# A change to a kernel

A Trainium2 kernel in Tile for eight cores. Each change is traced through the code before it is run; then its result is given, and at the end why.

## The inputs

From the reference program:

~~~python
kernel_name = 'mk_seq_preln_d1_jaxref_r8_dd4255'
~~~

The reference program's inputs, by name, type and shape, before any split over the cores:

~~~text
L0_attn_x: bfloat16 [2, 1024, 128]
L0_attn_nu_log: bfloat16 [64]
L0_attn_theta_log: bfloat16 [64]
L0_attn_gamma_log: bfloat16 [64]
L0_attn_B_re: bfloat16 [64, 128]
L0_attn_B_im: bfloat16 [64, 128]
L0_attn_C_re: bfloat16 [128, 64]
L0_attn_C_im: bfloat16 [128, 64]
L0_attn_D: bfloat16 [128, 128]
L0_ffn_Wr1: bfloat16 [128, 32]
L0_ffn_br1: bfloat16 [32]
L0_ffn_Wr2: bfloat16 [32, 8]
L0_ffn_br2: bfloat16 [8]
L0_ffn_Ws1: bfloat16 [128, 512]
L0_ffn_bs1: bfloat16 [512]
L0_ffn_Ws2: bfloat16 [512, 128]
L0_ffn_bs2: bfloat16 [128]
L0_ffn_We1: bfloat16 [8, 128, 512]
L0_ffn_be1: bfloat16 [8, 512]
L0_ffn_We2: bfloat16 [8, 512, 128]
L0_ffn_be2: bfloat16 [8, 128]
~~~

## The kernel

This version passes the check below.

~~~python
import math
import concourse.bass as bass
import concourse.tile as tile
from concourse import mybir
from concourse.libnrt import (
    PhysicalAddress,
    get_dma_mask_from_physical,
    logical_to_physical_core_id,
)
F32 = mybir.dt.float32
BF16 = mybir.dt.bfloat16
I32 = mybir.dt.int32
U32 = mybir.dt.uint32
AF = mybir.ActivationFunctionType
OP = mybir.AluOpType
ET = mybir.EngineType
N_ARMS = 512
CHUNK = 256
LN_EPS = 1e-5
def input_shard_spec():
    return {"L0_attn_x": ("core_a", ("core_b", "hbm"), None)}
def _phys(arm, rank):
    base = arm.logical - arm.logical % 8
    node = int(arm) // 128
    lg = base + rank
    return logical_to_physical_core_id(lg % 128, node & 1, trn_type="TRN2")
def _route(arm, rank):
    dst = PhysicalAddress.from_phys(_phys(arm, rank))
    mask = get_dma_mask_from_physical(arm.pa.phys % 128, dst.phys)
    return dst, mask
def _lowest(mask, n):
    out = 0
    for e in range(16):
        if mask >> e & 1 and n:
            out |= 1 << e
            n -= 1
    return out
def kernel(tc: tile.TileContext, ins: dict, outs: list) -> None:
    nc = tc.nc
    I = {k.replace("L0_attn_", "").replace("L0_ffn_", "f_"): v for k, v in ins.items()}
    out = outs[0]
    sb = tc.sbuf_pool(name="sb", bufs=1)
    ps = tc.psum_pool(name="ps", bufs=1)
    with sb as pool, ps as pp, nc.allow_low_precision(reason="bf16 activations"), \
            nc.allow_non_contiguous_dma(reason="small params"):
        _body(tc, nc, I, out, pool, pp)
def _body(tc, nc, I, out, pool, pp):
    groups = [list(range(8))]
    recv = pool.tile([128, 8, 2, 128], BF16, name="recv")
    gin = pool.tile([128, 6], BF16, name="gin")
    order = {ET.PE, ET.Activation, ET.DVE, ET.Pool, ET.SP}
    with tc.manual_schedule(engines=order):
        _work(tc, nc, I, out, pool, pp, recv, gin, groups)
def _work(tc, nc, I, out, pool, pp, recv, gin, groups):
    V, S, G, T, SP = nc.vector, nc.scalar, nc.gpsimd, nc.tensor, nc.sync
    E = 9
    def sbt(shape, dt, name):
        return pool.tile(shape, dt, name=name)
    def pst(shape, dt, tag):
        return pp.tile(shape, dt, name=tag, tag=tag, bufs={"A": 4, "B": 3, "D": 1}[tag])
    def spin(n):
        t = pst([128, 128], F32, "D")
        for _ in range(n):
            T.matmul(t[:], dz[:], dz[:], start=True, stop=True)
    lam = sbt([128, 3], BF16, "lam")
    x_sb = sbt([128, 2, 128], BF16, "x_sb")
    bcat = sbt([128, 128], BF16, "bcat")
    ccat = sbt([128, 128], BF16, "ccat")
    d_sb = sbt([128, 128], BF16, "d_sb")
    w1 = sbt([128, E, 512], BF16, "w1")
    w1t = sbt([128, E, 512], BF16, "w1t")
    w2 = sbt([128, E, 4, 128], BF16, "w2")
    wr1 = sbt([128, 32], BF16, "wr1")
    wr1t = sbt([128, 128], BF16, "wr1t")
    wr2 = sbt([128, 8], BF16, "wr2")
    b2 = sbt([128, 128], BF16, "b2")
    def dup(v):
        a = v[:]
        return bass.AP(a.tensor, a.offset, [[0, 2], [1, 64], [1, 1]])
    def row(v):
        return v[:].rearrange("(o i) -> o i", o=1)
    V.memset(wr1t[:], 0.0)
    V.memset(wr2[:], 0.0)
    G.dma_start(out=bcat[64:128, :], in_=I["B_im"][:, :])
    SP.dma_start(out=x_sb[:], in_=I["x"][0].rearrange("(h p) f -> p h f", p=128))
    SP.dma_start(out=lam[:, 0:1], in_=dup(I["theta_log"]))
    SP.dma_start(out=bcat[0:64, :], in_=I["B_re"][:, :])
    SP.dma_start(out=lam[:, 1:2], in_=dup(I["nu_log"]))
    SP.dma_start(out=lam[:, 2:3], in_=dup(I["gamma_log"]))
    sched1 = (1, 2, 3, 0, 4, 5, 6, 7, 8)
    def load_w1(e, n=1):
        if e:
            SP.dma_start(out=w1[:, e:e + n, :], in_=I["f_We1"][e - 1:e - 1 + n].rearrange("e c i -> c e i"))
        else:
            SP.dma_start(out=w1[:, 0, :], in_=I["f_Ws1"][:, :])
    def load_w2(e, n=1):
        if e:
            SP.dma_start(out=w2[:, e:e + n],
                         in_=I["f_We2"][e - 1:e - 1 + n].rearrange("e (p b) c -> p e b c", b=4))
        else:
            SP.dma_start(out=w2[:, 0], in_=I["f_Ws2"].rearrange("(p b) c -> p b c", b=4))
    load_w1(1, 2)
    SP.dma_start(out=ccat[:, 0:64], in_=I["C_re"][:, :])
    SP.dma_start(out=ccat[:, 64:128], in_=I["C_im"][:, :])
    SP.dma_start(out=d_sb[:], in_=I["D"][:, :])
    load_w1(3, 2)
    load_w1(0)
    SP.dma_start(out=wr1[:], in_=I["f_Wr1"][:, :])
    SP.dma_start(out=wr1t[127:128, 0:32], in_=row(I["f_br1"]))
    SP.dma_start(out=w1t[127:128, 1:9, :], in_=I["f_be1"][:, :].rearrange("(o e) i -> o e i", o=1))
    SP.dma_start(out=w1t[127:128, 0, :], in_=row(I["f_bs1"]))
    SP.dma_start(out=wr2[0:32, :], in_=I["f_Wr2"][:, :])
    SP.dma_start(out=wr2[32:33, :], in_=row(I["f_br2"]))
    load_w1(5, 2)
    load_w1(7, 2)
    load_w2(1, 2)
    load_w2(3, 2)
    load_w2(0)
    load_w2(5, 2)
    load_w2(7, 2)
    iq = sbt([128, 256], BF16, "iq")
    ident = iq[:, 0:128]
    proj = sbt([128, 128], BF16, "proj")
    cst = sbt([128, 8], F32, "cst")
    sg = sbt([128, 2], F32, "sg")
    zx = sbt([128, 256], BF16, "zx")
    r1 = sbt([128, 256], BF16, "r1")
    wgt = sbt([128, 2, 128], BF16, "wgt")
    stat = sbt([128, 2, 9], F32, "stat")
    stat2 = sbt([128, 2, 9], F32, "stat2")
    warm = sbt([128, 1], F32, "warm")
    dz = sbt([128, 128], BF16, "dz")
    ones = sbt([128, 128], BF16, "ones")
    V.memset(dz[:], 0.0)
    V.memset(cst[:, 0:1], math.pi / 2)
    S.activation(warm[:], cst[:, 0:1], AF.Silu)
    V.memset(iq[:], 0.0)
    V.memset(ones[:], 1.0)
    V.memset(cst[:, 1:2], math.e)
    V.memset(cst[:, 2:3], math.exp(-1.0))
    V.memset(cst[:, 3:5], -0.5)
    V.memset(cst[:, 5:6], 256.0)
    V.memset(cst[:, 6:7], 0.0)
    V.memset(sg[:], -1.0)
    V.memset(sg[0:64, 0:1], 1.0)
    for st in (stat, stat2):
        V.memset(st[:, :, 6:9], 0.0)
        V.memset(st[:, :, 8:9], 128 * LN_EPS)
    V.memset(proj[:], 0.0)
    V.memset(gin[:], 0.0)
    def fill(dst, ncol, base, val):
        G.affine_select(out=dst, in_=dst, pattern=[[-1, ncol]], compare_op=OP.not_equal,
                        fill=val, base=base, channel_multiplier=1)
    tpos = sbt([128, 256], F32, "tpos")
    for arm in tc.SwitchCoreId([ET.Pool], n=N_ARMS):
        G.iota(tpos[:], pattern=[[1, 256]], base=CHUNK * (arm.logical % 4), channel_multiplier=0,
               allow_small_or_imprecise_dtypes=True)
    fill(ident, 128, 0, 1.0)
    fill(iq[:, 128:192], 64, -64, 1.0)
    fill(iq[:, 192:256], 64, 0, -1.0)
    fill(proj[:], 128, 0, 1.0)
    G.affine_select(out=proj[:], in_=proj[:], pattern=[[0, 128]], compare_op=OP.not_equal,
                    fill=-1.0, base=-127, channel_multiplier=1)
    tsc = sbt([128, 256], F32, "tsc")
    V.tensor_scalar(out=tsc[:], in0=tpos[:], scalar1=1.0 / (2 * math.pi), scalar2=None, op0=OP.mult)
    V.memset(zx[:], 1.0)
    V.memset(r1[:], 0.0)
    S.copy(r1[32:33, :], zx[32:33, :])
    spin(20)
    par = sbt([128, 8], F32, "par")
    mv1 = sbt([128, 2, 2], F32, "mv1")
    rstd = sbt([128, 2], F32, "rstd")
    kint = sbt([128, 256], I32, "kint")
    frac = sbt([128, 2, 256], F32, "frac")
    cs = sbt([128, 2, 256], BF16, "cs")
    G.tensor_tensor(out=par[:, 0:1], in0=cst[:, 1:2], in1=lam[:, 0:1], op=OP.pow)
    for j in range(2):
        V.bn_stats(out=stat[:, j, 0:6], in_=x_sb[:, j])
    for j in range(2):
        V.bn_aggr(out=mv1[:, j], in_=stat[:, j])
    G.tensor_tensor(out=rstd[:], in0=mv1[:, :, 1], in1=cst[:, 3:5], op=OP.pow)
    xc = sbt([128, 2, 128], BF16, "xc")
    for j in range(2):
        V.tensor_scalar(out=xc[:, j], in0=x_sb[:, j], scalar1=mv1[:, j, 0:1], scalar2=None, op0=OP.subtract)
    V.tensor_scalar(out=kint[:], in0=tsc[:], scalar1=par[:, 0:1], scalar2=None, op0=OP.mult)
    V.scalar_tensor_tensor(out=frac[:, 1], in0=tsc[:], scalar=par[:, 0:1], in1=kint[:],
                           op0=OP.mult, op1=OP.subtract)
    G.tensor_tensor(out=par[:, 1:2], in0=cst[:, 1:2], in1=lam[:, 1:2], op=OP.pow)
    wT = pst([128, 256], F32, "B")
    T.matmul(wT[:], bcat[:], iq[:], start=True, stop=True)
    bu = sbt([128, 2, 128], BF16, "bu")
    S.copy(bu[:].rearrange("p k n -> p (k n)"), wT[:])
    G.tensor_tensor(out=par[:, 3:4], in0=cst[:, 2:3], in1=par[:, 1:2], op=OP.pow)
    xcT_ps = pst([128, 2, 128], BF16, "B")
    xcT = sbt([128, 256], BF16, "xcT")
    for j in range(2):
        T.transpose(xcT_ps[:, j], xc[:, j], ident)
    S.copy(xcT[:], xcT_ps[:].rearrange("p h t -> p (h t)"))
    spin(5)
    uv = [pst([128, 256], F32, "A") for _ in range(2)]
    for k in (1, 0):
        T.matmul(uv[k][:], bu[:, k], xcT[:], start=True, stop=True)
    V.scalar_tensor_tensor(out=frac[:, 0], in0=frac[:, 1], scalar=-1.0, in1=frac[:, 1], op0=OP.mult, op1=OP.max)
    S.activation(cs[:, 1], frac[:, 1], AF.Sin, scale=2 * math.pi)
    S.activation(cs[:, 0], frac[:, 0], AF.Sin, scale=-2 * math.pi, bias=cst[:, 0:1])
    dg = sbt([128, 2, 128], BF16, "dg")
    bx = pst([128, 2, 256], F32, "B")
    rsb = sbt([128, 256], BF16, "rsb")
    xT = sbt([128, 256], BF16, "xT")
    for j in range(2):
        V.tensor_scalar(out=dg[:, j], in0=ident, scalar1=rstd[:, j:j + 1], scalar2=None, op0=OP.mult)
    spin(5)
    for j in range(2):
        T.matmul(bx[:, 0, 128 * j:128 * j + 128], ones[:], dg[:, j], start=True, stop=True)
    for j in range(2):
        T.matmul(bx[:, 1, 128 * j:128 * j + 128], xc[:, j], dg[:, j], start=True, stop=True)
    S.copy(rsb[:], bx[:, 0])
    enter = tc.collective(replica_groups=groups, shared_outs=[gin[:]], sems=1, alternate_barrier_sems=True)
    cc = enter.__enter__()
    G.tensor_tensor(out=par[:, 2:3], in0=cst[:, 1:2], in1=lam[:, 2:3], op=OP.pow)
    gam = sbt([128, 2], F32, "gam")
    G.tensor_tensor(out=gam[:], in0=sg[:], in1=par[:, 2:3].to_broadcast([128, 2]), op=OP.mult)
    G.tensor_tensor(out=par[:, 4:5], in0=par[:, 3:4], in1=cst[:, 5:6], op=OP.pow)
    iota8 = sbt([128, 2, 8], F32, "iota8")
    G.iota(iota8[:], pattern=[[0, 2], [1, 8]], base=0, channel_multiplier=0,
           allow_small_or_imprecise_dtypes=True)
    rf = sbt([128, 128], F32, "rf")
    rpow = sbt([128, 256], BF16, "rpow")
    csr = sbt([128, 2, 256], BF16, "csr")
    rot = sbt([128, 2, 256], BF16, "rot")
    for k in (1, 0):
        V.tensor_tensor(out=rot[:, k], in0=uv[k][:], in1=cs[:, k], op=OP.mult)
    V.tensor_tensor_scan(out=rf[:, 0:32], data0=par[:, 3:4].to_broadcast([128, 32]),
                         data1=cst[:, 6:7].to_broadcast([128, 32]),
                         initial=1.0, op0=OP.mult, op1=OP.add)
    for n in (32, 64):
        S.activation(rf[:, n:2 * n], rf[:, 0:n], AF.Copy, scale=rf[:, n - 1:n])
    S.copy(xT[:], bx[:, 1])
    S.copy(rpow[:, 0:128], rf[:])
    S.activation(rpow[:, 128:256], rf[:], AF.Copy, scale=rf[:, 127:128])
    win = sbt([128, 256], BF16, "win")
    V.tensor_tensor(out=win[:], in0=rot[:, 0], in1=rot[:, 1], op=OP.add)
    V.tensor_tensor(out=win[:], in0=win[:], in1=rsb[:], op=OP.mult)
    gs = sbt([128, 256], BF16, "gs")
    V.tensor_tensor_scan(out=gs[:], data0=par[:, 3:4].to_broadcast([128, 256]), data1=win[:],
                         initial=0.0, op0=OP.mult, op1=OP.add)
    for arm in tc.SwitchCoreId([ET.Pool], n=N_ARMS):
        rank = arm.logical % 8
        q = rank % 4
        for d in range(-q, 4 - q):
            if d:
                dst, mask = _route(arm, rank + d)
                col = 3 - d if d > 0 else 2 - d
                cc.remote_dma(gin[:, col:col + 1], gs[:, 255:256], remote_sem=cc.sems[0],
                              pid=dst.pnc, routing_id=dst.rid, dma_engine_mask=_lowest(mask, 2))
    cc.wait_inc(cc.sems[0], 6, acquire=[gin[:]])
    enter.__exit__(None, None, None)
    def fold_mm(e, tag="A"):
        wp = pst([128, 512], F32, tag)
        T.matmul(wp[:], proj[:], w1[:, e], start=True, stop=True)
        return wp
    def fold(e, eng):
        wp = fold_mm(e)
        if eng is S:
            S.copy(w1t[0:127, e], wp[0:127])
        else:
            V.tensor_copy(out=w1t[0:127, e], in_=wp[0:127])
    cT = pst([128, 2, 128], BF16, "B")
    T.transpose(cT[:, 0], ccat[:], ident)
    T.transpose(cT[0:64, 1], ccat[:, 64:128], ident)
    T.transpose(cT[64:128, 1], ccat[:, 0:64], ident)
    dTp = pst([128, 128], BF16, "B")
    T.transpose(dTp[:], d_sb[:], ident)
    kc = sbt([128, 2, 128], BF16, "kc")
    for k in range(2):
        S.activation(kc[:, k], cT[:, k], AF.Copy, scale=gam[:, k:k + 1])
    dT = sbt([128, 128], BF16, "dT")
    S.copy(dT[:], dTp[:])
    fold(1, S)
    fold(2, S)
    wrp = pst([128, 32], F32, "B")
    T.matmul(wrp[:], proj[:], wr1[:], start=True, stop=True)
    S.copy(wr1t[0:127, 0:32], wrp[0:127, :])
    fold(3, S)
    fold(4, S)
    spin(4)
    ypt = [pst([128, 128], F32, "B") for _ in range(2)]
    yp = [t[:] for t in ypt]
    pcs = sbt([128, 2, 256], BF16, "pcs")
    for k in range(2):
        V.tensor_tensor(out=pcs[:, k], in0=cs[:, k], in1=gs[:], op=OP.mult)
    V.tensor_tensor(out=csr[:, 0], in0=cs[:, 0], in1=rpow[:], op=OP.mult)
    def toks(t, h):
        return t[:, h * 128:(h + 1) * 128]
    for j, y in enumerate(yp):
        T.matmul(y, ident, x_sb[:, j], start=True, stop=False)
        T.matmul(y, toks(xT[:], j), dT[:], start=False, stop=False)
        T.matmul(y, toks(pcs[:, 0], j), kc[:, 0], start=False, stop=False)
        T.matmul(y, toks(pcs[:, 1], j), kc[:, 1], start=False, stop=False)
    wr2h = sbt([128, 8], BF16, "wr2h")
    g0 = sbt([128, 3], F32, "g0")
    V.tensor_tensor_scan(out=g0[:], data0=par[:, 4:5].to_broadcast([128, 3]), data1=gin[:, 0:3],
                         initial=0.0, op0=OP.mult, op1=OP.add)
    V.tensor_tensor(out=csr[:, 1], in0=cs[:, 1], in1=rpow[:], op=OP.mult)
    kg = sbt([128, 2, 128], BF16, "kg")
    for k in range(2):
        V.tensor_scalar(out=kg[:, k], in0=kc[:, k], scalar1=g0[:, 2:3], scalar2=None, op0=OP.mult)
        for j, y in enumerate(yp):
            T.matmul(y, toks(csr[:, k], j), kg[:, k], start=False, stop=(k == 1))
    fold(0, S)
    V.memset(b2[:], 0.0)
    V.memset(wgt[:], 0.0)
    V.memset(wgt[:, :, 8:9], 1.0)
    mv2 = sbt([128, 2, 2], F32, "mv2")
    rs2 = sbt([128, 2], F32, "rs2")
    yc = sbt([128, 2, 128], BF16, "yc")
    xn = sbt([128, 2, 128], BF16, "xn")
    acc = sbt([128, 2, 128], F32, "acc")
    for h in range(2):
        V.bn_stats(out=stat2[:, h, 0:6], in_=yp[h])
    for h in range(2):
        V.bn_aggr(out=mv2[:, h], in_=stat2[:, h])
    for h in range(2):
        G.tensor_tensor(out=rs2[:, h:h + 1], in0=mv2[:, h, 1:2], in1=cst[:, 3:4], op=OP.pow)
    G.dma_start(out=b2[0:8, :], in_=I["f_be2"][:, :])
    G.dma_start(out=b2[8:9, :], in_=row(I["f_bs2"]))
    pieces = ((0, 0, 8), (1, 0, 6), (1, 6, 8))
    G.memset(recv[:].rearrange("m r a c -> m (r a c)").bitcast(F32), 0.0)
    enter = tc.collective(replica_groups=groups, shared_outs=[recv[:]], sems=3, alternate_barrier_sems=True)
    cc = enter.__enter__()
    for arm in tc.SwitchCoreId([ET.Pool], n=N_ARMS):
        if arm.logical % 8 == 0:
            for p, (h, lo, hi) in enumerate(pieces):
                cc.wait_inc(cc.sems[p], (hi - lo) * 16, acquire=[recv[64 * h:64 * h + 64, lo:hi]])
    ya = pst([128, 2, 128], F32, "B")
    for h in range(2):
        for a in range(2):
            o = ya[64 * a:64 * a + 64, h]
            pick = slice(128 * h + a, 128 * h + 128, 2)
            T.matmul(o, ident[:, a::2], x_sb[:, h], start=True, stop=False)
            T.matmul(o, xT[:, pick], dT[:], start=False, stop=False)
            for k in range(2):
                T.matmul(o, pcs[:, k, pick], kc[:, k], start=False, stop=False)
            for k in range(2):
                T.matmul(o, csr[:, k, pick], kg[:, k], start=False, stop=(k == 1))
    fold(5, S)
    for h in range(2):
        V.tensor_scalar(out=yc[:, h], in0=yp[h], scalar1=mv2[:, h, 0:1], scalar2=None, op0=OP.subtract)
    V.tensor_scalar(out=wr2h[:], in0=wr2[:], scalar1=0.5, scalar2=None, op0=OP.mult)
    zp = [pst([128, 128], F32, t) for t in "DB"]
    perm = ident.rearrange("p (m a) -> p a m", a=2)
    V.tensor_scalar(out=xn[:, 0], in0=yc[:, 0], scalar1=rs2[:, 0:1], scalar2=None, op0=OP.mult)
    V.tensor_scalar(out=xn[:, 1], in0=yc[:, 1], scalar1=rs2[:, 1:2], scalar2=None, op0=OP.mult)
    for h in range(2):
        T.matmul(zp[h][:].rearrange("p (a m) -> p a m", a=2), xn[:, h], perm, start=True, stop=True)
        if h == 0:
            f6 = fold_mm(6)
    V.tensor_copy(out=zx[0:127, 0:128], in_=zp[0][0:127, :])
    S.copy(zx[0:127, 128:256], zp[1][0:127, :])
    V.tensor_copy(out=w1t[0:127, 6], in_=f6[0:127])
    hss, hsh = {}, {}
    def up_mm(e, g):
        hp = pst([128, 2, 256], F32, "A")
        for k in range(2):
            T.matmul(hp[:, k], w1t[:, e, 2 * g + k::4], zx[:], start=True, stop=True)
        return hp
    def up(e, g):
        up_act(e, g, up_mm(e, g))
    def up_act(e, g, hp):
        hs = pool.tile([128, 2, 256], BF16, name="hs", tag="hs", bufs=12)
        S.activation(hs[:], hp[:], AF.Silu)
        hss[e, g] = hs
    def up_half(e, h):
        up_half_act(e, h, up_half_mm(e, h))
    def up_half_mm(e, h):
        hp = pst([128, 4, 128], F32, "A")
        for b in range(4):
            T.matmul(hp[:, b], w1t[:, e, b::4], toks(zx[:], h), start=True, stop=True)
        return hp
    def up_half_act(e, h, hp):
        hs = pool.tile([128, 4, 128], BF16, name="hs", tag="hs", bufs=12)
        S.activation(hs[:], hp[:], AF.Silu)
        hsh[e, h] = hs
    def down(e, h, o, stop=True):
        for b in range(4):
            if (e, h) in hsh:
                hs = hsh[e, h][:, b]
            else:
                hs = toks(hss[e, b // 2][:, b % 2], h)
            T.matmul(o, hs, w2[:, e, b], start=(b == 0), stop=(b == 3 and stop))
    def down_half(e, h, tag):
        o = pst([128, 128], F32, tag)
        down(e, h, o[:])
        combine(e, h, o[:])
    w = sbt([128, 2, 8], F32, "w")
    res = [sbt([128, 128], BF16, f"res{h}") for h in range(2)]
    def combine(e, h, o):
        V.scalar_tensor_tensor(out=acc[:, h] if e < 8 else res[h][:], in0=o,
                               scalar=w[:, h, e - 1:e], in1=acc[:, h],
                               op0=OP.mult, op1=OP.add)
    up_half(1, 0)
    rp = pst([128, 256], F32, "D")
    T.matmul(rp[:], wr1t[:], zx[:], start=True, stop=True)
    V.tensor_scalar(out=r1[0:32, :], in0=rp[0:32, :], scalar1=0.0, scalar2=None, op0=OP.max)
    V.tensor_copy(out=acc[:], in_=ya[:])
    up_half(2, 0)
    up_half(1, 1)
    lp = pst([128, 2, 8], F32, "D")
    for h in range(2):
        T.matmul(lp[:, h], r1[:, h * 128:(h + 1) * 128], wr2h[:], start=True, stop=True)
    rt = sbt([128, 2, 48], F32, "rt")
    m8, th, rc, eq0, eq1, sc = (rt[:, :, 8 * k:8 * k + 8] for k in range(6))
    idx = sbt([128, 2, 8], U32, "idx")
    idf = sbt([128, 2, 8], F32, "idf")
    wab = sbt([128, 2, 2, 8], F32, "wab")
    for h in range(2):
        V.max(out=m8[:, h], in_=lp[:, h])
    V.tensor_tensor(out=th, in0=m8[:, :, 0:1].to_broadcast([128, 2, 8]), in1=m8, op=OP.subtract)
    S.activation(th, th, AF.Tanh)
    f7 = fold_mm(7, "B")
    up_half(2, 1)
    up(3, 0)
    u31 = up_mm(3, 1)
    for h in range(2):
        V.max_index(out=idx[:, h], in_max=m8[:, h], in_values=lp[:, h])
    V.tensor_copy(out=idf[:, :, 0:2], in_=idx[:, :, 0:2])
    def is_top(k, eq):
        V.tensor_tensor(out=eq, in0=iota8[:], in1=idf[:, :, k:k + 1].to_broadcast([128, 2, 8]),
                        op=OP.is_equal)
    V.tensor_scalar(out=th, in0=th, scalar1=1.0, scalar2=None, op0=OP.add)
    is_top(0, eq0)
    V.reciprocal(out=rc, in_=th)
    is_top(1, eq1)
    V.tensor_reduce(out=sc[:, :, 0:1], in_=rc, axis=mybir.AxisListType.X, op=OP.add)
    V.tensor_scalar(out=eq0, in0=eq0, scalar1=0.5, scalar2=None, op0=OP.mult)
    V.tensor_scalar(out=sc[:, :, 1:2], in0=sc[:, :, 0:1], scalar1=-4.0, scalar2=16.0, op0=OP.mult, op1=OP.add)
    V.scalar_tensor_tensor(out=wab[:, 0], in0=eq1, scalar=0.5, in1=eq0, op0=OP.mult, op1=OP.add)
    V.reciprocal(out=sc[:, :, 2:3], in_=sc[:, :, 1:2])
    V.scalar_tensor_tensor(out=wab[:, 1], in0=eq1, scalar=-0.5, in1=eq0, op0=OP.mult, op1=OP.add)
    V.scalar_tensor_tensor(out=sc[:, :, 3:4], in0=rc[:, :, 1:2], scalar=1.0, in1=sc[:, :, 2:3],
                           op0=OP.subtract, op1=OP.mult)
    V.tensor_copy(out=w1t[0:127, 7], in_=f7[0:127])
    f8 = fold_mm(8, "D")
    obank = {}
    def down2(e):
        obank[e] = pst([128, 2, 128], F32, "B")
        for h in range(2):
            down(e, h, obank[e][:, h])
    def combine2(e):
        for h in range(2):
            combine(e, h, obank[e][:, h])
    up_act(3, 1, u31)
    S.activation(sc[:, :, 4:5], sc[:, :, 3:4], AF.Tanh)
    for h in range(2):
        V.scalar_tensor_tensor(out=w[:, h], in0=wab[:, 1, h], scalar=sc[:, h, 4:5], in1=wab[:, 0, h],
                               op0=OP.mult, op1=OP.add)
    V.tensor_copy(out=wgt[:, :, 0:8], in_=w[:])
    V.tensor_copy(out=w1t[0:127, 8], in_=f8[0:127])
    down2(1)
    up(0, 0)
    down2(2)
    up(0, 1)
    up(4, 0)
    up(4, 1)
    wts = sbt([128, 2, 128], BF16, "wts")
    wtp = pst([128, 2, 128], BF16, "A")
    for h in range(2):
        T.transpose(wtp[:, h], wgt[:, h, :], ident)
    down2(3)
    V.tensor_copy(out=wts[:], in_=wtp[:])
    wb = sbt([128, 2, 256], BF16, "wb")
    for k in range(2):
        src = wts[6 + k:7 + k].rearrange("p h t -> p (h t)")
        SP.dma_start(out=wb[:, k], in_=bass.AP(src.tensor, src.offset, [src.ap[0], [0, 128], [1, 256]]))
    combine2(1)
    combine2(2)
    combine2(3)
    o0 = {}
    def down_base(h, tag):
        o0[h] = pst([128, 128], F32, tag)
        down(0, h, o0[h][:], stop=False)
        T.matmul(o0[h][:], wts[:, h], b2[:], start=False, stop=False)
    up(5, 0)
    up(5, 1)
    hsw = {}
    def weigh(e, h, eng):
        hsw[e, h] = pool.tile([128, 4, 128], BF16, name="hw", tag="hw", bufs=4)
        wv = wb[:, e - 7:e - 6, h * 128:(h + 1) * 128].to_broadcast([128, 4, 128])
        eng.tensor_tensor(out=hsw[e, h][:], in0=hsh[e, h][:], in1=wv, op=OP.mult)
    def down_on(e, h):
        for b in range(4):
            T.matmul(o0[h][:], hsw[e, h][:, b], w2[:, e, b], start=False, stop=(b == 3 and e == 8))
    def finish(h):
        V.tensor_tensor(out=res[h][:], in0=acc[:, h], in1=o0[h][:], op=OP.add)
    up_half(6, 0)
    down2(4)
    combine2(4)
    up_half(7, 0)
    down_half(5, 0, "B")
    weigh(7, 0, V)
    up_half(8, 0)
    down_half(6, 0, "B")
    weigh(8, 0, V)
    up_half(6, 1)
    down_half(5, 1, "B")
    up_half(7, 1)
    weigh(7, 1, V)
    down_base(0, "D")
    up_half(8, 1)
    down_on(7, 0)
    down_on(8, 0)
    finish(0)
    o61 = pst([128, 128], F32, "B")
    down(6, 1, o61[:])
    down_base(1, "B")
    weigh(8, 1, V)
    combine(6, 1, o61[:])
    down_on(7, 1)
    down_on(8, 1)
    finish(1)
    rows = out.rearrange("b (q h m a) c -> h m (b q) (a c)", q=4, h=2, a=2)
    for h, lo, hi in pieces:
        SP.dma_start(
            out=rows[h, :, lo:hi],
            in_=recv[64 * h:64 * h + 64, lo:hi].rearrange("m r a c -> m r (a c)"),
        )
    for arm in tc.SwitchCoreId([ET.Pool], n=N_ARMS):
        rank = arm.logical % 8
        dst, mask = _route(arm, 0)
        for p, (h, lo, hi) in enumerate(pieces):
            if lo <= rank < hi:
                for a in range(2):
                    cc.remote_dma(recv[64 * h:64 * h + 64, rank, a, :], res[h][64 * a:64 * a + 64, :],
                                  remote_sem=cc.sems[p], pid=dst.pnc, routing_id=dst.rid,
                                  dma_engine_mask=_lowest(mask, 8))
    enter.__exit__(None, None, None)
~~~

## The check

Each version is built for the chip and then run in the instruction-level simulator with its race detector on. The run must end, and the outputs must be finite and agree with the reference within bounds. A version can fail by a data race, a semaphore race, a deadlock, NaN or inf, wrong values, a read of memory that it has not written, or a refusal by the build. The simulator fills memory that was never written with NaN and refuses most reads of bytes that still belong to an earlier tile. Tile gives a tile its slot at its first write; tiles of one tag take their slots in the order in which the code first writes them, while other ready work may be reordered; a deadlock over slots is found when the kernel is built. The race detector takes semaphore waits and drains, with what follows from them, as order. Queue order serves between TensorE's matmuls and transposes, except in the row-tile case below; on another engine it does not order a compute instruction's write after an earlier compute instruction's read, whatever the distance. It also counts as data races, when nothing orders them, two engines on one PSUM bank and 32-partition quadrant, reads included; two matmuls from different row tiles of one tiling mode into one bank and quadrant; and two Pool instructions in which different Q7 cores both read or both write the same 16 partitions, the cores being counted from each operand's start partition. A wait on an engine's compute instruction covers its earlier compute instructions. Most reads of SBUF or PSUM bytes last written under another tensor's name are refused, padding included.

## Change 1, to the kernel above

~~~diff
--- before.py
+++ after.py
@@ -204,17 +204,14 @@
     S.activation(cs[:, 1], frac[:, 1], AF.Sin, scale=2 * math.pi)
     S.activation(cs[:, 0], frac[:, 0], AF.Sin, scale=-2 * math.pi, bias=cst[:, 0:1])
     dg = sbt([128, 2, 128], BF16, "dg")
-    bx = pst([128, 2, 256], F32, "B")
+    bx = pst([128, 256], F32, "B")
     rsb = sbt([128, 256], BF16, "rsb")
     xT = sbt([128, 256], BF16, "xT")
     for j in range(2):
         V.tensor_scalar(out=dg[:, j], in0=ident, scalar1=rstd[:, j:j + 1], scalar2=None, op0=OP.mult)
-    spin(5)
     for j in range(2):
-        T.matmul(bx[:, 0, 128 * j:128 * j + 128], ones[:], dg[:, j], start=True, stop=True)
-    for j in range(2):
-        T.matmul(bx[:, 1, 128 * j:128 * j + 128], xc[:, j], dg[:, j], start=True, stop=True)
-    S.copy(rsb[:], bx[:, 0])
+        T.matmul(bx[:, 128 * j:128 * j + 128], ones[:], dg[:, j], start=True, stop=True)
+    S.copy(rsb[:], bx[:])
     enter = tc.collective(replica_groups=groups, shared_outs=[gin[:]], sems=1, alternate_barrier_sems=True)
     cc = enter.__enter__()
     G.tensor_tensor(out=par[:, 2:3], in0=cst[:, 1:2], in1=lam[:, 2:3], op=OP.pow)
@@ -235,7 +232,6 @@
                          initial=1.0, op0=OP.mult, op1=OP.add)
     for n in (32, 64):
         S.activation(rf[:, n:2 * n], rf[:, 0:n], AF.Copy, scale=rf[:, n - 1:n])
-    S.copy(xT[:], bx[:, 1])
     S.copy(rpow[:, 0:128], rf[:])
     S.activation(rpow[:, 128:256], rf[:], AF.Copy, scale=rf[:, 127:128])
     win = sbt([128, 256], BF16, "win")
@@ -281,22 +277,23 @@
     wrp = pst([128, 32], F32, "B")
     T.matmul(wrp[:], proj[:], wr1[:], start=True, stop=True)
     S.copy(wr1t[0:127, 0:32], wrp[0:127, :])
-    fold(3, S)
-    fold(4, S)
-    spin(4)
     ypt = [pst([128, 128], F32, "B") for _ in range(2)]
     yp = [t[:] for t in ypt]
     pcs = sbt([128, 2, 256], BF16, "pcs")
     for k in range(2):
         V.tensor_tensor(out=pcs[:, k], in0=cs[:, k], in1=gs[:], op=OP.mult)
+    V.tensor_tensor(out=xT[:], in0=xcT[:], in1=rsb[:], op=OP.mult)
     V.tensor_tensor(out=csr[:, 0], in0=cs[:, 0], in1=rpow[:], op=OP.mult)
     def toks(t, h):
         return t[:, h * 128:(h + 1) * 128]
+    def perm(t):
+        return t.rearrange("p (m a) -> p a m", a=2)
     for j, y in enumerate(yp):
-        T.matmul(y, ident, x_sb[:, j], start=True, stop=False)
-        T.matmul(y, toks(xT[:], j), dT[:], start=False, stop=False)
-        T.matmul(y, toks(pcs[:, 0], j), kc[:, 0], start=False, stop=False)
-        T.matmul(y, toks(pcs[:, 1], j), kc[:, 1], start=False, stop=False)
+        T.matmul(y, perm(ident), x_sb[:, j], start=True, stop=False)
+        T.matmul(y, perm(toks(pcs[:, 0], j)), kc[:, 0], start=False, stop=False)
+        T.matmul(y, perm(toks(pcs[:, 1], j)), kc[:, 1], start=False, stop=False)
+    for j, y in enumerate(yp):
+        T.matmul(y, perm(toks(xT[:], j)), dT[:], start=False, stop=False)
     wr2h = sbt([128, 8], BF16, "wr2h")
     g0 = sbt([128, 3], F32, "g0")
     V.tensor_tensor_scan(out=g0[:], data0=par[:, 4:5].to_broadcast([128, 3]), data1=gin[:, 0:3],
@@ -306,7 +303,9 @@
     for k in range(2):
         V.tensor_scalar(out=kg[:, k], in0=kc[:, k], scalar1=g0[:, 2:3], scalar2=None, op0=OP.mult)
         for j, y in enumerate(yp):
-            T.matmul(y, toks(csr[:, k], j), kg[:, k], start=False, stop=(k == 1))
+            T.matmul(y, perm(toks(csr[:, k], j)), kg[:, k], start=False, stop=(k == 1))
+    fold(3, S)
+    fold(4, S)
     fold(0, S)
     V.memset(b2[:], 0.0)
     V.memset(wgt[:], 0.0)
@@ -332,31 +331,21 @@
         if arm.logical % 8 == 0:
             for p, (h, lo, hi) in enumerate(pieces):
                 cc.wait_inc(cc.sems[p], (hi - lo) * 16, acquire=[recv[64 * h:64 * h + 64, lo:hi]])
-    ya = pst([128, 2, 128], F32, "B")
-    for h in range(2):
-        for a in range(2):
-            o = ya[64 * a:64 * a + 64, h]
-            pick = slice(128 * h + a, 128 * h + 128, 2)
-            T.matmul(o, ident[:, a::2], x_sb[:, h], start=True, stop=False)
-            T.matmul(o, xT[:, pick], dT[:], start=False, stop=False)
-            for k in range(2):
-                T.matmul(o, pcs[:, k, pick], kc[:, k], start=False, stop=False)
-            for k in range(2):
-                T.matmul(o, csr[:, k, pick], kg[:, k], start=False, stop=(k == 1))
     fold(5, S)
     for h in range(2):
         V.tensor_scalar(out=yc[:, h], in0=yp[h], scalar1=mv2[:, h, 0:1], scalar2=None, op0=OP.subtract)
     V.tensor_scalar(out=wr2h[:], in0=wr2[:], scalar1=0.5, scalar2=None, op0=OP.mult)
     zp = [pst([128, 128], F32, t) for t in "DB"]
-    perm = ident.rearrange("p (m a) -> p a m", a=2)
     V.tensor_scalar(out=xn[:, 0], in0=yc[:, 0], scalar1=rs2[:, 0:1], scalar2=None, op0=OP.mult)
+    V.tensor_copy(out=acc[:, 0], in_=yp[0])
     V.tensor_scalar(out=xn[:, 1], in0=yc[:, 1], scalar1=rs2[:, 1:2], scalar2=None, op0=OP.mult)
     for h in range(2):
-        T.matmul(zp[h][:].rearrange("p (a m) -> p a m", a=2), xn[:, h], perm, start=True, stop=True)
+        T.matmul(zp[h][:], xn[:, h], ident, start=True, stop=True)
         if h == 0:
             f6 = fold_mm(6)
     V.tensor_copy(out=zx[0:127, 0:128], in_=zp[0][0:127, :])
     S.copy(zx[0:127, 128:256], zp[1][0:127, :])
+    V.tensor_copy(out=acc[:, 1], in_=yp[1])
     V.tensor_copy(out=w1t[0:127, 6], in_=f6[0:127])
     hss, hsh = {}, {}
     def up_mm(e, g):
@@ -402,7 +391,6 @@
     rp = pst([128, 256], F32, "D")
     T.matmul(rp[:], wr1t[:], zx[:], start=True, stop=True)
     V.tensor_scalar(out=r1[0:32, :], in0=rp[0:32, :], scalar1=0.0, scalar2=None, op0=OP.max)
-    V.tensor_copy(out=acc[:], in_=ya[:])
     up_half(2, 0)
     up_half(1, 1)
     lp = pst([128, 2, 8], F32, "D")
~~~

### Trace

1. The hunks, in order.
 - Hunk 1: `bx` shrinks from `[128, 2, 256]` to `[128, 256]` F32 (tag B). One `spin(5)` (tag D) goes, as do the two matmuls that produced the normalised transpose. `rsb` is copied from `bx[:]`.
 - Hunk 2: `S.copy(xT[:], bx[:, 1])` goes.
 - Hunk 3: `fold(3, S)`, `fold(4, S)` and `spin(4)` leave this place. `xT` is now made by a Vector product of `xcT` and `rsb`. `perm` becomes a function. The `yp` matmuls take `perm(...)` as stationary operand, with the `xT` term in a second loop.
 - Hunk 4: the `csr` terms are permuted likewise; folds 3 and 4 come after them (tag A).
 - Hunk 5: `ya` (tag B) and its matmuls go, as does the variable `perm`. `acc[:, 0]` and `acc[:, 1]` are copied from `yp`, and `zp` uses plain `ident`.
 - Hunk 6: `V.tensor_copy(out=acc[:], in_=ya[:])` goes.

2. `bx`. The two remaining matmuls write columns 0..127 and 128..255, 1 KiB in one 2 KiB bank, both with `start=True`. The Trainium skill's PSUM page says such a flag clears the has_written bits of the whole bank but not the data. Does the second clear hurt the first? Neither half is accumulated on afterwards, so the first half stays as data. `S.copy(rsb[:], bx[:])` has 256 columns on both sides. `rsb[p, t]` is the column sum of diag(rstd), which is rstd of token t on every partition.

3. Is `xT` the same value as before? The old value was `xc[:, j]` transposed times `dg`, that is xc[t, f] times bf16(rstd[t]), rounded to bf16. The new line is `V.tensor_tensor(out=xT[:], in0=xcT[:], in1=rsb[:], op=OP.mult)`. `xcT` is the bf16 transpose of the same `xc`, and `rsb` holds bf16 rstd, since a sum with one nonzero term is exact. The product is rounded once to bf16. The numbers agree.

4. Who writes those bytes before the read? `S.copy(xcT[:], xcT_ps...)` writes all 256 columns of `xcT`; the `rsb` copy writes all 256 of `rsb`. Both stand earlier on ScalarE, and Tile adds the cross-engine waits. All three operands are `[128, 256]` bf16 in SBUF starting at partition 0, so both inputs start in one quadrant. The neighbours on Vector are the `pcs` products before and `csr[:, 0]` after; neither touches `xT`. The only readers of `xT` are now the permuted matmuls after it, since the `ya` readers went. Closed.

5. The permutation. `t.rearrange("p (m a) -> p a m", a=2)` gives column c = 64a + m the token 2m + a. For c=0 it is token 0, c=1 token 2, c=63 token 126, c=64 token 1, c=127 token 127. So row 64a+m of `yp[j]` holds token 128j+2m+a. The removed code wrote `ya[64 * a:64 * a + 64, h]` from `slice(128 * h + a, 128 * h + 128, 2)`, where row m is the same token. All of the terms (`ident`, `pcs` twice, `xT`, `csr` twice) are permuted, so no row mixes tokens.

6. Is a stationary operand of shape `[128, 2, 64]` legal? Its partitions are dim 0 with one row per step; the later dims have steps 1 and 2 within the row. The SBUF page gives an operand as one address with step/count pairs in a 4-D layout, so two free dims fit. The column count is 128 and the output has 128 partitions. The last index is 2·63+1 = 127 inside each 128-column slice: for `toks(..., 1)` that is column 255 of 256. The Trainium skill states no shape check of the builder on this operand; that remains the smaller uncertainty. `iq[:, 0:128]` was rearranged in the same way for a moving operand, so the view itself forms.

7. Accumulation in `yp`. Each `ypt` tile is padded to its own bank. Each bank sees `start=True` from the `x_sb` matmul, then pcs 0, pcs 1, xT, csr 0, csr 1 with `start=False`, and `stop` only at k == 1. The groups interleave over j, but in different banks, so one group's clear does not reach the other. All matmuls use K=128, hence no different row tiles.

8. LN and the transposed input. `bn_stats`, `mv2`, `rs2`, `yc` and `xn` are per row, in the permuted order throughout. Formerly `xn` was in token order and the `perm` moving operand placed token 2m+a at column 64a+m. Now `xn` rows are already permuted and `T.matmul(zp[h][:], xn[:, h], ident, ...)` is a plain transpose. `zx` columns therefore have the old order. The router, weights and `res[h][64 * a:64 * a + 64, :]` follow `zx` as before.

9. The residual. Old `acc[:, h]` was `ya[:, h]`; step 5 makes `yp[h]` equal to it row by row. Are both halves written before `combine`? `acc[:, 0]` sits between the two `xn` lines and `acc[:, 1]` after the `zx` copy. The first `combine2(1)` is far later on Vector. The copies do not alter `yp`, so `yc`, computed beforehand, is unaffected.

10. Slots of tag B, three banks: wT 0, xcT_ps 1, bx 2, cT 0, dTp 1, wrp 2, ypt0 0, ypt1 1, zp[1] 2, f7 0, the obank of `down2(1)` 1, that of `down2(2)` 2. Can one wait form a cycle? wrp needs the `rsb` copy, which is earlier on ScalarE. ypt0 needs the `kc` activations; these need `gam`, which Pool makes before its remote DMAs. ypt1 needs the `dT` copy. zp[1] needs the `wr1t` copy, already placed before. f7 needs `acc[:, 0]` read, and slot 1 needs `acc[:, 1]` read; both Vector copies read finished `yp`, and what stands before them on Vector (`xn`, which needs `rs2` from Pool, and for the second also `zx` from `zp[0]`) does not need f7. No cycle.

11. Tag A, four banks: uv[1] 0, uv[0] 1, fold 1 in 2, fold 2 in 3, fold 3 in 0, fold 4 in 1, fold 0 in 2, fold 5 in 3, f6 in 0, `up_half(1, 0)` in 1. Fold 3 needs the `rot` product of uv[1], well earlier on Vector. On ScalarE the copies keep the order 1, 2, wrp, 3, 4, 0, 5, matching TensorE. Folds 3 and 4 now sit behind `kg`, which waits for `gin`; Pool sends and waits for `gin` without needing any fold. Rows 0..126 of `w1t[:, 3]` and `w1t[:, 4]` are still written before `up(3, 0)` and `up(4, 0)`. Tag D only loses spin tiles that nothing reads.

12. PSUM bank conflicts: could the late `acc` copies meet another engine in the `yp` banks? `yp` is read only by Vector, after its last matmul (waited on through `bn_stats`). During `acc[:, 1]` ScalarE reads zp[1] in bank slot 2, a different one. The next TensorE write to slots 0 and 1 waits for the tile release from step 10. Closed.

13. Names and semaphores. No line still uses `ya`, `bx[:, 1]` or `perm` as a value; the former assignment, which would have rebound the function, is removed. Collectives keep their counts: 6 on `gin`, and (hi-lo)·16 per piece. No wait was attached to the removed blocks by hand.

14. Weighing. No certain or possible fault was found. The riskiest new access is Vector's read of `yp` for `acc`, closed by matching row order (`rearrange("p (m a) -> p a m", a=2)` against the old `pick`) and by the release that f7 waits for. The remaining doubt is builder acceptance of the two-dim stationary view. The forecast is that the version runs and agrees with the reference.

Verdict before the run: it passes the check (chance of passing: 88 in 100).

### Result

The version was refused by the build.

~~~text
AssertionError: matmul: the stationary operand (lhsT) lowers to [[256, 128], [1, 2], [2, 64]], which must be a [K, M] pattern with exactly one free dimension (got 3 dims including the partition dim); slice or rearrange lhsT so its free dims merge (the compiler back end: "RHS AP can only have one free dimension")
~~~

## Trying a fix

The build refuses a stationary operand that lowers to [[256, 128], [1, 2], [2, 64]]. The pair [256, 128] is the 128 partitions of `iq` at a row of 256, so the operand is `perm(ident)` in `T.matmul(y, perm(ident), x_sb[:, j], ...)`. The view "p (m a) -> p a m" adds free steps 1 and 2 with counts 2 and 64. They do not merge, and a stationary operand may have one free dimension. Step 6 only doubted this acceptance. The same slip stands in the `pcs`, `xT` and `csr` matmuls. A repair must give one free dimension and keep token 2m+a in row 64a+m. Slicing `[:, a::2]` into rows 64a to 64a+63 does so, as the removed `ya` matmuls did; permuted copies would need further tiles and Vector views.

~~~diff
--- before.py
+++ after.py
@@ -287,12 +287,13 @@
     def toks(t, h):
         return t[:, h * 128:(h + 1) * 128]
-    def perm(t):
-        return t.rearrange("p (m a) -> p a m", a=2)
+    def ymm(j, lhs, rhs, start=False, stop=False):
+        for a in range(2):
+            T.matmul(ypt[j][64 * a:64 * a + 64, :], lhs[:, a::2], rhs, start=start, stop=stop)
     for j, y in enumerate(yp):
-        T.matmul(y, perm(ident), x_sb[:, j], start=True, stop=False)
-        T.matmul(y, perm(toks(pcs[:, 0], j)), kc[:, 0], start=False, stop=False)
-        T.matmul(y, perm(toks(pcs[:, 1], j)), kc[:, 1], start=False, stop=False)
+        ymm(j, ident, x_sb[:, j], start=True)
+        ymm(j, toks(pcs[:, 0], j), kc[:, 0])
+        ymm(j, toks(pcs[:, 1], j), kc[:, 1])
     for j, y in enumerate(yp):
-        T.matmul(y, perm(toks(xT[:], j)), dT[:], start=False, stop=False)
+        ymm(j, toks(xT[:], j), dT[:])
     wr2h = sbt([128, 8], BF16, "wr2h")
     g0 = sbt([128, 3], F32, "g0")
@@ -304,5 +305,5 @@
         V.tensor_scalar(out=kg[:, k], in0=kc[:, k], scalar1=g0[:, 2:3], scalar2=None, op0=OP.mult)
         for j, y in enumerate(yp):
-            T.matmul(y, perm(toks(csr[:, k], j)), kg[:, k], start=False, stop=(k == 1))
+            ymm(j, toks(csr[:, k], j), kg[:, k], stop=(k == 1))
     fold(3, S)
     fold(4, S)
~~~

Each stationary operand now has one free dimension, 64 elements at step 2, as in the former `ya` matmuls. The new risk is two groups open together in one bank. Their outputs lie in quadrants 0-1 and 2-3, and the Trainium skill's PSUM page makes `first_mm` clear bits per bank and quadrant, so neither clears the other. All operands use 128 rows, hence one row tile. Slots and row order are unchanged. A pass is likely, short of a second hidden fault. Chance of passing: 88 in 100.

The patched version passed the check.

The run confirms that one free dimension per stationary operand is accepted and that results agree; the patched version was not run on a chip. The patch cures the fault for the check. It gives up part of the saving: 24 half-height matmuls fill `yp` instead of 12, against 36 for `yp` and `ya` before the change. The cause's "so the operand is `perm(ident)`" does not follow from the row of 256: `xT` has that row too. `perm(ident)` is the likely one, as the first such matmul.

## Why change 1 failed

Two free dims such as these, with counts 2 and 64, merge only if the outer step equals the inner step times its count. For `perm` that would be 2·64 = 128, and the outer step is 1. The builder wants exactly one free dimension on `lhsT`; that rule comes from the message.

Before the change, the `yp` matmuls took plain 128-column slices and the `ya` matmuls took one stepped slice per `a`. The two-dimensional `perm` view was only a moving operand.

On a chip. The build refuses this version, so no program exists and nothing reaches a chip.

The trace in hindsight. Step 6 went wrong: "The SBUF page gives an operand as one address with step/count pairs in a 4-D layout, so two free dims fit." It stretched a general encoding to the stationary operand, then leaned on the old `perm`, which it knew to be a moving operand; that showed only that the view forms. It called the builder's acceptance the smaller uncertainty. Step 14 went wrong too: it found no possible fault and named Vector's read of `yp` as the riskiest access, while it left the stationary view as the remaining doubt.

The printed code held a warning. The removed `ya` loop used `ident[:, a::2]` and `xT[:, pick]`, one matmul per `a`, each with a single free dimension of step 2; the stationary `w1t[:, e, b::4]` also has only one, of step 4. That is a hint rather than the rule, but it should have made the doubt of step 6 the main one.

The row order of steps 5, 8 and 9 and the slots of steps 10 and 11 hold on recount. The failing version was refused before they could be tested; the patched version keeps them and passed. One clause of step 11 is wrong: Pool does not wait for `gin` at `cc.wait_inc`. `cc.wait_inc` only declares the count, and the later read of `gin` on Vector, in the `g0` scan, waits for it; that read needs no fold either, so the conclusion stands. Step 7 describes one group per bank. The patched version has two open in each, in different quadrants, so its pass bears on that arrangement instead.

To carry over. When a change puts a rearranged view into a matmul's `lhsT`, write out its step/count pairs and confirm the free dims merge into one; a view accepted as a moving operand proves nothing for the stationary one.
